# A change to a kernel

A Trainium2 kernel in raw Bass. Each change is traced through the code before it is run; then its result is given, and at the end why.

## The inputs

From the reference program:

~~~python
kernel_name = 'mk_rec_standalone_d1_rec_r8_85f9b7'
~~~

The reference program's inputs, by name, type and shape:

~~~text
r_sequence_ids: int32 [2048, 200]
r_retrieved_indices: int32 [2048, 50]
L0_rec_item_embeddings: float32 [12500, 512]
L0_rec_W_rec: float32 [512, 512]
L0_rec_b_rec: float32 [512]
L0_rec_gate_W: float32 [512, 1024]
L0_rec_gate_b: float32 [512]
L0_rec_proj_W: float32 [12500, 512]
L0_rec_proj_b: float32 [12500]
~~~

## The kernel

This version passes the check below. Parts that the changes do not touch are left out, as marked.

~~~python
from collections import deque
from contextlib import ExitStack
import concourse.bass as bass
from concourse import mybir
F32 = mybir.dt.float32
F16 = mybir.dt.float16
I32 = mybir.dt.int32
U8 = mybir.dt.uint8
ALU = mybir.AluOpType
ACT = mybir.ActivationFunctionType
AX = mybir.AxisListType
P = 128
G = 512
KH = 4
H = 512
QUAD = 4
UNIT = 8
RING = 6
# ... lines 19 to 22 left out
LANES = 2
LANE = 4
# ... lines 25 to 28 left out
ROW_SLOTS = 3
BANKS = 5
COUNT_BANKS = 3
# ... lines 32 to 42 stand in the diff
        self.seq_len, self.top_k = seq_len, top_k
        self.users, self.items, self.hidden = users, items, hidden
        self.low_seq = seq_len - P
        self.chunks = -(-items // P)
        self.pairs = self.chunks // 2
        self.groups = users // G
        self.blocks = users // P
        self.quads = G // QUAD
        self.units = G // UNIT
        self.width = next(n for n in range(512, 0, -1) if items % n == 0)
        self.strips = items // self.width
# ... lines 54 to 56 left out
        assert self.groups == 4 and self.rounds * SLOT == top_k
        assert self.items + self.copies - 1 <= self.chunks * P
        self.place_batches()
    def quads_by(self, i, half=1):
# ... lines 61 to 63 left out
    def place_batches(self):
# ... lines 65 to 74 left out
        done = 0
# ... lines 76 to 97 left out
def pooling_program(nc, pl, ids, ret_ids, emb, w_rec_t, b_rec, w_gate_t, b_gate, proj_t, proj_b,
                    emb_parts, pool_dram, ret_dram, out):
    NQ, NP, NG, NB, K = pl.chunks, pl.pairs, pl.groups, pl.blocks, pl.top_k
    NS, W = pl.strips, pl.width
    GROUP_BLOCKS = G // P
# ... lines 103 to 106 left out
        return sum(1 for turn, j in STEPS if turn <= t)
    def group_of_step(t, j):
        return j // GROUP_BLOCKS if t < NS else t // NS + 1
    with ExitStack() as scope:
        def sem(name):
            return scope.enter_context(nc.semaphore(name))
        def sb(name, shape, dt):
            return scope.enter_context(nc.sbuf_tensor(name, shape, dt))
        counts = sb("counts", [P, 2 * NQ * G], U8)
        ring = sb("ring", [P, RING * 2 * 2 * H], F16)
        mid = sb("mid", [P, STAGE * 4096 + CVT * 2048], U8)
        keys = sb("keys", [P, 12288 + 2 * 8 * NQ * 2 * 2], U8)
        row_hots_t = sb("row_hots", [P, 2 * 8 * P * 2], F16)
# ... lines 120 to 124 left out
        ones_f = sb("ones_f", [P, P], F32)
        identity = sb("identity", [P, P], F32)
        b_rec_t = sb("b_rec_t", [P, KH], F32)
        b_gate_t = sb("b_gate_t", [P, KH], F32)
        norm = sb("norm", [P, NORM], F32)
        small = sb("small", [P, 4], F32)
        expo = sb("expo", [P, 1], I32)
# ... lines 132 to 134 left out
        strip_sq = sb("strip_sq", [P, NS], F32)
        strip_scale = sb("strip_scale", [P, NS], F32)
        strip_unscale = sb("strip_unscale", [P, NS], F32)
        out_scale = sb("out_scale", [P, 2, 2], F32)
        def part_of(tile, at, bytes_, dt):
            return tile[:, at:at + bytes_].bitcast(dt)
        counts_v = counts[:].rearrange("p (t c u) -> p t c u", t=2, c=NQ)
        ring_v = ring[:].rearrange("p (s c t h) -> p s c t h", s=RING, c=2, t=2)
        stage = part_of(mid, 0, STAGE * 4096, F32).rearrange("p (s c h) -> p s c h", s=STAGE, c=2)
        cvt = part_of(mid, STAGE * 4096, CVT * 2048, F16).rearrange("p (s c u) -> p s c u", s=CVT, c=2)
        pool_out = part_of(mid, 0, 8192, F32).rearrange("p (m u) -> p m u", m=KH)
        raw = part_of(keys, 0, 4096, I32)
        chunk_of = part_of(keys, 4096, 4096, F32)
        clamped = part_of(keys, 4096, 4096, I32)
        row_key = part_of(keys, 8192, 2048, F16)
# ... lines 150 to 155 stand in the diff
        scratch_at = side + 3 * NORM_CHUNKS * H * 4
        wrapped = part_of(counts, scratch_at, NB * K * 4, F32)
        chunk_i = part_of(counts, scratch_at + NB * K * 4, NB * K * 4, I32)
# ... lines 159 to 170 stand in the diff
        parts_at = side + 2 * SW * 4
        strip_parts = part_of(counts, parts_at, 2 * 2 * SW * 2, F16).rearrange("p (s t k w) -> p s t k w", s=2, t=2, k=KH)
        square_junk = part_of(counts, parts_at, 2 * SW * 4, F32).rearrange("p (s k w) -> p s k w", s=2, k=KH)
        bias_at = parts_at + 2 * 2 * SW * 2
        bias = part_of(counts, bias_at, 2 * W * 4, F32).rearrange("p (s w) -> p s w", s=2)
        strip_pairs = -(-(2 * SW * 4) // (2 * G))
        bias_pairs = -(-(bias_at + 2 * W * 4 - side) // (2 * G))
# ... lines 178 to 180 left out
        slots.append(part_of(mid, 8192, 4096, F32).rearrange("p (a h) -> p a h", a=SLOT))
        slots += [part_of(counts, slots_at + 4096 * a, 4096, F32).rearrange("p (a h) -> p a h", a=SLOT) for a in range(3)]
        assert slots_at + 3 * 4096 <= 2 * NQ * G
        rows = ring[:, 0:ROW_SLOTS * ROWS * W * 2].bitcast(F32).rearrange("p (s v w) -> p s v w", s=ROW_SLOTS, v=ROWS)
        fused = [part_of(area, 0, 2 * KH * 2 * G * 2, F16).rearrange("p (t k u) -> p t k u", t=2, k=KH)
                 for area in (keys, mid)]
        pooled_ps = scope.enter_context(nc.psum_tensor("pooled_ps", [P, KH, 512], F32))
        count_ps = scope.enter_context(nc.psum_tensor("count_ps", [P, COUNT_BANKS, 512], F32))
        spare_ps = scope.enter_context(nc.psum_tensor("spare_ps", [P, 512], F32))
        dense_ps = [count_ps[:, 0], count_ps[:, 1]]
# ... lines 191 to 224 left out
        rec_in = sem("rec_in")
        gate_in = sem("gate_in")
        pool_in = sem("pool_in")
# ... lines 228 to 233 stand in the diff
        fused_summed = sem("fused_summed")
        fused_scaled = sem("fused_scaled")
        fused_high = sem("fused_high")
        fused_low = sem("fused_low")
# ... lines 238 to 241 left out
        strip_scaled = sem("strip_scaled")
# ... lines 243 to 247 left out
        def wait_pair(eng, p):
            g, i = divmod(p, NP)
            if i == NP - 1:
                eng.wait_ge(pooled_done, KH * (g + 1))
# ... lines 252 to 274 left out
        def _(sp):
            def load_ids(g):
                if g > 0:
                    sp.wait_ge(ids_ready, g)
                sp.dma_start(raw, ids[:, g]).then_inc(ids_in, 16)
            def load_stage(i):
                sp.dma_start(stage[:, i % STAGE], table[:, 2 * i:2 * i + 2]).then_inc(stage_in[i % STAGE], 16)
            def store_parts(i):
                sp.wait_ge(low_made, i + 1)
                sp.dma_start(parts[:, 2 * i:2 * i + 2], ring_v[:, i % RING]).then_inc(ring_stored[i % RING], 16)
            def load_parts(p):
                i = p % NP
                wait_pair(sp, p - RING)
                if p - RING < NP:
                    sp.wait_ge(ring_stored[p % RING], 16 * ((p - RING) // RING + 1))
                sp.wait_ge(ring_stored[i % RING], 16 * (i // RING + 1))
                sp.dma_start(ring_v[:, p % RING], parts[:, 2 * i:2 * i + 2]).then_inc(ring_in[p % RING], 16)
            def store_pool(g):
                sp.wait_ge(pooled_moved, KH * (g + 1))
                sp.dma_start(pool_dram[g], pool_out).then_inc(pool_stored, 16)
# ... lines 295 to 301 stand in the diff
                if t >= 2:
                    sp.wait_ge(strip_low, t - 1)
                sp.dma_start(strip[:, t % 2], proj[:, :, c * W:(c + 1) * W]).then_inc(strip_in[t % 2], 16)
            def load_bias(t):
                c = t % NS
                if t >= 2:
                    sp.wait_ge(logits_moved, ended(t - 2))
                sp.dma_start(bias[:, t % 2], proj_b.rearrange("(a n) -> a n", a=1)[:, c * W:(c + 1) * W]
                             .broadcast_to((P, W))).then_inc(bias_in[t % 2], 16)
            load_ids(0)
            sp.dma_start(ret_rows[:], ret_ids).then_inc(ret_ids_in, 16)
            sp.dma_start(b_rec_t[:], b_rec).then_inc(biases_in, 16)
            sp.dma_start(b_gate_t[:], b_gate).then_inc(biases_in, 16)
            for n in range(NORM):
                if n >= 3:
                    sp.wait_ge(norm_squared, n - 2)
# ... lines 318 to 329 left out
            for g in range(1, NG):
                for i in range(NP):
                    load_parts(g * NP + i)
                    if i == 12:
                        store_pool(g - 1)
# ... lines 335 to 347 stand in the diff
                            load_strip(0)
                            load_strip(1)
            sp.wait_ge(cvt_made, (NG - 1) * NP + bias_pairs)
            load_bias(0)
            load_pool(2)
            store_pool(NG - 1)
# ... lines 354 to 360 stand in the diff
        @block0.gpsimd
        def _(pool):
            source = emb.rearrange("p (c h) -> (p c) h", h=H)
            def column(block, n):
                return bass.IndirectOffsetOnAxis(ret_rows[:, block * K + n:block * K + n + 1], 0)
            def gather_batch(block, r):
                group = pl.group_of[block, r]
                event = pl.freed_by[block, r]
                if event is not None:
                    kind = event[0]
                    if kind == "low":
                        pool.wait_ge(low_made, NP)
                    elif kind == "cvt":
                        pool.wait_ge(cvt_made, NG * NP)
# ... lines 375 to 388 left out
            def gather_lane(block, turn):
                lane = block if block < LANES else 0
                for n in range(turn * LANE, min(turn * LANE + LANE, K)):
                    a = n % LANE
                    to, landed = gathered[:, lane * LANE + a], sum_in[lane][a]
                    if turn == 0:
                        pool.indirect_dma_start(to, None, source, column(block, n)).then_inc(landed, 16)
                    else:
                        pool.wait_ge(landed, lane_landed(block, a) - 16 * len(range(a, K, LANE)) + 16 * turn)
                        pool.indirect_dma_start(to, None, source, column(block, n), compute_op=ALU.add).then_inc(landed, 16)
# ... lines 399 to 415 left out
            def load_ret(g):
                assert stored >= 4 * g + 4
                for block in range(4 * g, 4 * g + 4):
                    wait_ret_stored(pool, block)
# ... lines 420 to 426 stand in the diff
                if index == 3:
                    store_lane(0)
# ... lines 429 to 459 left out
        def _(dve):
# ... lines 461 to 489 left out
            def split_low(i):
                dve.wait_ge(high_made, i + 1)
                dve.scalar_tensor_tensor(ring_v[:, i % RING, :, 1, :], stage[:, i % STAGE], small[:, 1:2],
                                         ring_v[:, i % RING, :, 0, :], ALU.mult, ALU.subtract).then_inc(low_made, 1)
# ... lines 494 to 502 left out
            def move_pooled(g):
                if g > 0:
                    dve.wait_ge(pool_stored, 16 * g)
                for m in range(KH):
                    dve.wait_ge(pooled_done, KH * g + m + 1)
                    dve.tensor_tensor(pool_out[:, m], pooled_ps[:, m], recip[:], ALU.mult).then_inc(pooled_moved, 1)
            def finish_lane(block):
                at = (block if block < LANES else 0) * LANE
                for a in range(LANE):
                    dve.wait_ge(sum_in[at // LANE][a], lane_landed(block, a))
                dve.tensor_tensor(gathered[:, at:at + 2], gathered[:, at:at + 2], gathered[:, at + 2:at + 4], ALU.add)
                dve.drain()
                dve.tensor_tensor(gathered[:, at], gathered[:, at], gathered[:, at + 1], ALU.add).then_inc(lane_made, 1)
# ... lines 516 to 527 left out
            def mix(g):
                dve.wait_ge(dense_moved, 12 * (g + 1))
# ... lines 530 to 533 left out
                dve.drain().then_inc(gate_used, 1)
                dve.tensor_tensor(user_t, user_t, ret_t, ALU.add).then_inc(fused_made, 1)
            def scale_fused(g):
# ... lines 537 to 540 left out
                dve.drain().then_inc(fused_scaled, 1)
            def fused_part(g, part):
                return fused[g // 2][:, part, :, (g % 2) * G:(g % 2 + 1) * G]
            def low_fused(g):
                dve.wait_ge(fused_high, g + 1)
                dve.scalar_tensor_tensor(fused_part(g, 1), user_t, fused_scale[:, g:g + 1], fused_part(g, 0),
                                         ALU.mult, ALU.subtract).then_inc(fused_low, 1)
            def scale_strip(c):
                dve.wait_ge(strip_summed, c + 1)
                dve.drain()
                scale_from_squares(dve, spare_ps[:, c % 2:c % 2 + 1], expo[:], strip_scale[:, c:c + 1],
                                   strip_unscale[:, c:c + 1])
                dve.drain().then_inc(strip_scaled, 1)
            def low_strip(t):
                c = t % NS
                dve.wait_ge(strip_high, t + 1)
                dve.scalar_tensor_tensor(strip_parts[:, t % 2, 1], strip[:, t % 2], strip_scale[:, c:c + 1],
                                         strip_parts[:, t % 2, 0], ALU.mult, ALU.subtract).then_inc(strip_low, 1)
            def scale_out(t):
                c = t % NS
                first, last = (0, 2) if t < NS else (t // NS + 1, t // NS + 2)
# ... lines 562 to 574 stand in the diff
            dve.tensor_scalar(last_row_i, last_row_i, pl.copies - 1, None, ALU.bitwise_and)
            dve.drain()
            dve.tensor_scalar(last_row, last_row_i, float(pl.items - 1), None, ALU.add)
# ... lines 578 to 580 left out
            def make_ret_rows(first, last):
                at = slice(first * K, last * K)
                dve.tensor_scalar(wrapped[:, at], ret_rows[:, at], 0.0, float(pl.items), ALU.is_lt, ALU.mult)
                dve.drain()
                dve.tensor_tensor(wrapped[:, at], wrapped[:, at], ret_rows[:, at], ALU.add)
                dve.drain()
                dve.tensor_scalar(ret_rows[:, at], wrapped[:, at], 0.0, last_row, ALU.max, ALU.min)
# ... lines 588 to 611 left out
            for g in range(NG):
# ... lines 613 to 616 left out
                for i in range(NP):
# ... lines 618 to 623 left out
                    if g + 1 < NG:
# ... lines 625 to 627 left out
                    if g == 0 and i + 3 < NP:
                        split_low(i + 3)
                    before = adds_by_pass(g, i - 1) if i > 0 else adds_by_pass(g - 1, NP - 1)
# ... lines 631 to 637 stand in the diff
                            low_strip(0)
                if g + 2 < NG:
                    prepare_ids(g + 2)
                    make_hots((g + 2) * pl.units)
                    make_hots((g + 2) * pl.units + 1)
            move_pooled(NG - 1)
# ... lines 644 to 646 left out
            for n, (t, j) in enumerate(STEPS):
# ... lines 648 to 653 left out
                dve.scalar_tensor_tensor(rows[:, r % ROW_SLOTS, v], logit_ps[n % BANKS][:, 0:W],
                                         out_scale[:, t % 2, j // GROUP_BLOCKS:j // GROUP_BLOCKS + 1], bias[:, t % 2],
                                         ALU.mult, ALU.add).then_inc(logits_moved, 1)
                if j == 1 and t + 1 < NS:
                    scale_strip(t + 1)
                if j == (3 if t < NS else 1) and t + 1 < TURNS:
                    low_strip(t + 1)
                    if (t + 1) % NS > 0:
                        scale_out(t + 1)
# ... lines 663 to 669 stand in the diff
                    dve.drain()
        @block0.scalar
        def _(act):
            def move_quad(q):
                g, k = divmod(q, pl.quads)
                act.wait_ge(quad_counted, q + 1)
                act.activation(counts_v[:, g % 2, :, k * QUAD:(k + 1) * QUAD],
                               count_ps[:, q % COUNT_BANKS, 0:QUAD * NQ].rearrange("p (u c) -> p c u", u=QUAD),
                               ACT.Copy).then_inc(quad_moved, 1)
            def square_norm(n):
                act.wait_ge(norm_in[n % 3], 16 * (n // 3 + 1))
                act.activation(norm_stage[:, n % 3], norm_stage[:, n % 3], ACT.Square, accum_out=norm[:, n:n + 1])\
                    .then_inc(norm_squared, 1)
            def split_high(i):
# ... lines 684 to 687 left out
                act.activation(ring_v[:, i % RING, :, 0, :], stage[:, i % STAGE], ACT.Copy, scale=small[:, 1:2])\
                    .then_inc(high_made, 1)
            def widen(p):
                g, i = divmod(p, NP)
                if i == 0:
                    act.wait_ge(quad_moved, (g + 1) * pl.quads)
# ... lines 694 to 716 stand in the diff
            def high_fused(g):
                act.wait_ge(fused_scaled, g + 1)
                if g == 0:
                    act.wait_ge(quad_counted, NG * pl.quads)
                    act.wait_ge(present_counted, NG)
                if g == 2:
                    act.wait_ge(pool_stored, 16 * NG)
# ... lines 724 to 737 stand in the diff
                if c >= 2:
                    act.wait_ge(logits_made, ended(c - 2))
                act.activation(square_junk[:, c % 2], strip[:, c % 2], ACT.Square, accum_out=strip_sq[:, c:c + 1])\
                    .then_inc(strip_squared, 1)
            def high_strip(t):
                c = t % NS
                act.wait_ge(strip_in[t % 2], 16 * (t // 2 + 1))
                act.wait_ge(strip_scaled, c + 1)
                if t >= 2:
                    act.wait_ge(logits_made, ended(t - 2))
                act.activation(strip_parts[:, t % 2, 0], strip[:, t % 2], ACT.Copy, scale=strip_scale[:, c:c + 1])\
                    .then_inc(strip_high, 1)
            def store_rows(r):
                t, j = STEPS[r * ROWS]
                c = t % NS
                first = group_of_step(t, j) * GROUP_BLOCKS
# ... lines 754 to 771 left out
            for g in range(NG):
                moved = 0
                for i in range(NP):
# ... lines 775 to 777 left out
                    if g + 1 < NG:
# ... lines 779 to 781 left out
                        if g == 0 and i + 3 < NP:
                            split_high(i + 3)
                        if i == NP - 1:
# ... lines 785 to 791 stand in the diff
                            act.wait_ge(cvt_made, NP * (NG - 1) + i)
                            high_strip(0)
# ... lines 794 to 800 stand in the diff
                    store_rows(n // ROWS - 1)
            store_rows(LAST // ROWS - 1)
# ... lines 803 to 805 left out
        def _(pe):
            def count_present(g):
# ... lines 808 to 810 left out
                asked = present[:].rearrange("p (k t v) -> p k t v", t=2, v=2)
                for part in range(2):
                    last = pe.matmul(spare_ps[:].rearrange("p (k v) -> p k v", v=2), ones_h[:], asked[:, :, part, :],
                                     start=(part == 0), stop=(part == 1))
                last.then_inc(present_counted, 1)
            def count_quad(q):
# ... lines 817 to 820 left out
                for u in range(QUAD):
                    pair, v = divmod(q % 2 * QUAD + u, 2)
                    to = count_ps[:, q % COUNT_BANKS, u * NQ:(u + 1) * NQ]
                    for part in range(2):
                        last = pe.matmul(to, row_hots[:, slot, pair * 2 + part, :, v],
                                         chunk_hots[:, slot, pair * 2 + part, :, v],
                                         start=(part == 0), stop=(part == 1))
                last.then_inc(quad_counted, 1)
            def pool_half(g, i, half):
# ... lines 830 to 836 left out
                for m in range(half * KH // 2, (half + 1) * KH // 2):
                    if i == 0 and g > 0:
                        pe.wait_ge(pooled_moved, KH * (g - 1) + m + 1)
                    for c in range(2):
                        for part in range(2):
                            last = pe.matmul(pooled_ps[:, m], ring_v[:, p % RING, c, part, m * P:(m + 1) * P],
                                             cvt[:, p % CVT, c], start=(i == 0 and c == 0 and part == 0),
                                             stop=(i == NP - 1 and c == 1 and part == 1))
                    if i == NP - 1:
# ... lines 846 to 895 stand in the diff
            def make_logits(n):
                t, j = STEPS[n]
# ... lines 898 to 900 left out
                if j % GROUP_BLOCKS == 0:
                    pe.wait_ge(fused_low, g + 1)
                if n == 0:
                    pe.wait_ge(pooled_moved, KH * NG)
# ... lines 905 to 907 left out
                for k in range(KH):
                    for at, (f, w) in enumerate(((0, 0), (0, 1), (1, 0))):
                        last = pe.matmul(logit_ps[n % BANKS][:, 0:W], fused[g // 2][:, f, k, at_user:at_user + P],
                                         strip_parts[:, t % 2, w, k, :],
                                         start=(k == 0 and at == 0), stop=(k == KH - 1 and at == 2))
                last.then_inc(logits_made, 1)
            pe.wait_ge(consts_made, 1)
            count_present(0)
            for q in range(pl.quads):
                count_quad(q)
                if q == 108:
                    pe.wait_ge(norm_squared, NORM)
                    pe.matmul(pooled_ps[:, 0, 0:NORM], ones_f[:], norm[:], start=True, stop=True)\
                        .then_inc(norm_summed, 1)
            for g in range(NG):
                counted = 0
                for i in range(NP):
                    if g == 0 and i == 0:
                        pe.wait_ge(scale_made, 1)
                    if g + 1 < NG and i == 10:
                        count_present(g + 1)
                    for half in range(2):
                        while g + 1 < NG and counted < pl.quads_by(i, half):
                            count_quad((g + 1) * pl.quads + counted)
# ... lines 932 to 945 stand in the diff
    dve.tensor_scalar(expo, expo, float(EXP_BIAS + 2), None, ALU.add)
    dve.drain()
    dve.tensor_scalar(expo, expo, 1, None, ALU.logical_shift_right)
    dve.drain()
    dve.tensor_scalar(expo, expo, -1.0, float(2 * EXP_BIAS + F16_TOP + 1), ALU.mult, ALU.add)
    dve.drain()
    dve.tensor_scalar(expo, expo, float(2 * EXP_BIAS - 1), None, ALU.min)
    dve.drain()
    dve.tensor_scalar(scale.bitcast(I32), expo, 23, None, ALU.logical_shift_left)
    dve.drain()
    dve.tensor_scalar(expo, expo, -1.0, float(2 * EXP_BIAS), ALU.mult, ALU.add)
    dve.drain()
    dve.tensor_scalar(unscale.bitcast(I32), expo, 23, None, ALU.logical_shift_left)
def kernel(r_sequence_ids, r_retrieved_indices, L0_rec_item_embeddings, L0_rec_W_rec, L0_rec_b_rec,
# ... lines 960 to 965 left out
    items, hidden = table.shape
# ... lines 967 to 993 left out
~~~

## The check

Each version is built for the chip and then run in the instruction-level simulator with its race detector on. The run must end, and the outputs must be finite and agree with the reference within bounds. A version can fail by a data race, a semaphore race, a deadlock, NaN or inf, wrong values, a read of memory that it has not written, or a refusal by the build. The simulator fills memory that was never written with NaN and refuses most reads of bytes that still belong to an earlier tile. The race detector takes semaphore waits and drains, with what follows from them, as order. Queue order serves between TensorE's matmuls and transposes, except in the row-tile case below; on another engine it does not order a compute instruction's write after an earlier compute instruction's read, whatever the distance. It also counts as data races, when nothing orders them, two engines on one PSUM bank and 32-partition quadrant, reads included; two matmuls from different row tiles of one tiling mode into one bank and quadrant; and two Pool instructions in which different Q7 cores both read or both write the same 16 partitions, the cores being counted from each operand's start partition. A wait on an engine's compute instruction covers its earlier compute instructions. Most reads of SBUF or PSUM bytes last written under another tensor's name are refused, padding included.

## Change 1, to the kernel above

~~~diff
--- before.py
+++ after.py
@@ -32,11 +32,23 @@
 ABSENT = 512.0
 F16_TOP = 14
 EXP_BIAS = 127
-PIECES_PASS = {0: (7, 8, 9, 10, 11, 12, 13, 14, 15, 16, 17, 18), 1: (28, 29, 30, 31, 33, 34, 35, 36, 37, 38, 39, 40)}
-PIECES_LOGITS = {2: (100, 102, 104, 106, 112, 113, 114, 115, 117, 119, 121, 123),
-                 3: (160, 162, 164, 166, 256, 257, 258, 259, 261, 263, 265, 267)}
-MIX_PASS, SUM_PASS, LOW_PASS = {0: 20, 1: 42}, {0: 23, 1: 45}, {0: 24, 1: 46}
-MIX_LOGITS, SUM_LOGITS, LOW_LOGITS = {2: 125, 3: 270}, {2: 130, 3: 275}, {2: 132, 3: 277}
+USER, TURN, GATE = range(3)
+FIRST_TURN = [(kind, m) for kind in (TURN, USER, GATE) for m in range(KH)]
+FIRST_USER = [(kind, m) for kind in (USER, TURN, GATE) for m in range(KH)]
+ORDER = {0: FIRST_TURN, 1: FIRST_TURN, 2: FIRST_USER, 3: FIRST_USER}
+PASS = {
+    0: dict(pool=10, pieces=(8, 9, 10, 11, 12, 13, 14, 15, 21, 22, 23, 24), square=16, sum=17, high=18, low=19,
+            mix=26, fsum=28, flow=29),
+    1: dict(pool=32, pieces=(33, 33, 34, 34, 35, 35, 36, 36, 42, 43, 44, 45), square=37, sum=38, high=39, low=40,
+            mix=46, fsum=48, flow=48),
+}
+LOGITS = {
+    2: dict(pool=96, pieces=(100, 102, 104, 106, 112, 113, 114, 115, 124, 126, 128, 130), square=117, sum=119, high=120,
+            low=122, mix=132, fsum=137, flow=139),
+    3: dict(pool=150, pieces=(152, 154, 156, 158, 256, 257, 258, 259, 268, 270, 272, 274), square=261, sum=263, high=264,
+            low=266, mix=276, fsum=281, flow=283),
+}
+WEIGHTS = dict(square=(3, 4), sum=5, high=(6, 7), low=(6, 7))
 ADDS_PASS = (0, 26, 52, 126)
 class Plan:
     def __init__(self, seq_len, top_k, users, items, hidden):
@@ -150,6 +162,7 @@
         chunk_key = part_of(keys, 10240, 2048, F16)
         chunk_hots = part_of(keys, 12288, 2 * 8 * NQ * 4, F16).rearrange("p (s k c v) -> p s k c v", s=2, k=8, v=2)
         row_hots = row_hots_t[:].rearrange("p (s k c v) -> p s k c v", s=2, k=8, v=2)
+        ret_high_t = sb("ret_high_part", [P, KH * G], F16)
         present = sb("present", [P, 2 * G], F16)
         side = 2 * NQ * G // 2
         norm_stage = part_of(counts, side, 3 * NORM_CHUNKS * H * 4, F32).rearrange("p (s n) -> p s n", s=3)
@@ -159,12 +172,27 @@
         columns_i = part_of(counts, scratch_at + 2 * NB * K * 4, P * 4, I32)
         last_row_i = part_of(counts, scratch_at + 2 * NB * K * 4 + P * 4, 4, I32)
         last_row = part_of(counts, scratch_at + 2 * NB * K * 4 + P * 4 + 4, 4, F32)
-        w_rec = part_of(counts, 0, 8192, F32).rearrange("p (k n) -> p k n", k=KH)
-        w_gate = part_of(counts, 8192, 16384, F32).rearrange("p (k n) -> p k n", k=2 * KH)
-        pool_t = part_of(counts, 24576, 8192, F32).rearrange("p (k u) -> p k u", k=KH)
-        gate_t = pool_t
+        w_rec = part_of(counts, 0, 8192, F16).rearrange("p (t k n) -> p t k n", t=2, k=KH)
+        w_gate = part_of(counts, 8192, 16384, F16).rearrange("p (t k n) -> p t k n", t=2, k=2 * KH)
+        pool_t = part_of(counts, 32768, 8192, F32).rearrange("p (k u) -> p k u", k=KH)
+        gate_t = row_hots_t[:].bitcast(F32).rearrange("p (k u) -> p k u", k=KH)
         user_t = part_of(counts, 32768, 8192, F32).rearrange("p (k u) -> p k u", k=KH)
         ret_t = part_of(counts, 40960, 8192, F32).rearrange("p (k u) -> p k u", k=KH)
+        user_parts = part_of(counts, 24576, 8192, F16).rearrange("p (t k u) -> p t k u", t=2, k=KH)
+        pool_parts = user_parts
+        user_junk = part_of(counts, 24576, 8192, F32).rearrange("p (k u) -> p k u", k=KH)
+        ret_high = ret_high_t[:].rearrange("p (k u) -> p k u", k=KH)
+        ret_low = [present[:].rearrange("p (k u) -> p k u", k=KH // 2),
+                   part_of(keys, 16384, 2048, F16).rearrange("p (k u) -> p k u", k=KH // 2)]
+        ret_junk = gate_t
+        few = part_of(keys, 16384 + 2048, 128, F32)
+        weight_sq, weight_scale, weight_unscale = few[:, 0:2], few[:, 2:4], few[:, 4:6]
+        user_unscale = few[:, 6:7]
+        both_sq, both_scale, gate_unscale = few[:, 8:16], few[:, 16:20], few[:, 20:24]
+        raw_rec = part_of(counts, 24576, 8192, F32).rearrange("p (k n) -> p k n", k=KH)
+        raw_gate = part_of(counts, 32768, 16384, F32).rearrange("p (k n) -> p k n", k=2 * KH)
+        w_rec_junk = part_of(counts, 0, 8192, F32).rearrange("p (k n) -> p k n", k=KH)
+        w_gate_junk = part_of(counts, 8192, 16384, F32).rearrange("p (k n) -> p k n", k=2 * KH)
         ret_raw = row_hots_t[:].bitcast(F32).rearrange("p (b h) -> p b h", b=4)
         SW = KH * W
         strip = part_of(counts, side, 2 * SW * 4, F32).rearrange("p (s k w) -> p s k w", s=2, k=KH)
@@ -228,6 +256,18 @@
         raw_in = sem("raw_in")
         dense_made = sem("dense_made")
         dense_moved = sem("dense_moved")
+        weight_squared = sem("weight_squared")
+        weight_summed = sem("weight_summed")
+        weight_scaled = sem("weight_scaled")
+        weight_high = sem("weight_high")
+        weight_low = sem("weight_low")
+        pool_high = sem("pool_high")
+        pool_low = sem("pool_low")
+        both_squared = sem("both_squared")
+        both_summed = sem("both_summed")
+        both_scaled = sem("both_scaled")
+        both_high = sem("both_high")
+        both_low = sem("both_low")
         gate_used = sem("gate_used")
         fused_made = sem("fused_made")
         fused_squared = sem("fused_squared")
@@ -295,7 +335,9 @@
             def load_pool(g):
                 sp.wait_ge(pool_stored, 16 * (g + 1))
                 if g > 0:
-                    sp.wait_ge(gate_used, g)
+                    sp.wait_ge(fused_low, g)
+                else:
+                    sp.wait_ge(weight_low, 2)
                 sp.dma_start(pool_t, pool_dram[g]).then_inc(pool_in, 16)
             def load_strip(t):
                 c = t % NS
@@ -335,13 +377,13 @@
                     if i == 20 and g == 1:
                         load_ids(3)
                     if g == NG - 1:
-                        if i == 5:
+                        if i == 4:
                             sp.wait_ge(cvt_made, (NG - 1) * NP)
-                            sp.dma_start(w_rec, w_rec_t.rearrange("(k p) n -> p k n", p=P)).then_inc(rec_in, 16)
+                            sp.dma_start(raw_rec, w_rec_t.rearrange("(k p) n -> p k n", p=P)).then_inc(rec_in, 16)
+                            sp.dma_start(raw_gate, w_gate_t.rearrange("(k p) n -> p k n", p=P)).then_inc(gate_in, 16)
+                        if i == 14:
                             load_pool(0)
-                        if i == 8:
-                            sp.dma_start(w_gate, w_gate_t.rearrange("(k p) n -> p k n", p=P)).then_inc(gate_in, 16)
-                        if i == 29:
+                        if i == 35:
                             load_pool(1)
                         if i == 34:
                             sp.wait_ge(cvt_made, (NG - 1) * NP + strip_pairs)
@@ -354,7 +396,7 @@
             for t in range(TURNS):
                 if t + 2 < TURNS:
                     load_strip(t + 2)
-                if t == 17:
+                if t == 18:
                     load_pool(3)
                 if t + 1 < TURNS:
                     load_bias(t + 1)
@@ -420,7 +462,7 @@
                 if g == 0:
                     pool.wait_ge(quad_counted, NG * pl.quads)
                 else:
-                    pool.wait_ge(dense_made, 12 * (g - 1) + 8)
+                    pool.wait_ge(gate_used, g)
                 pool.dma_start(ret_raw, ret_dram[:, 4 * g:4 * g + 4]).then_inc(raw_in, 16)
             stored = SUMMED
             for index, (block, r) in enumerate(pl.batches):
@@ -562,13 +604,60 @@
                 dve.drain()
                 dve.tensor_scalar(out_scale[:, t % 2, 0:last - first], fused_unscale[:, first:last],
                                   strip_unscale[:, c:c + 1], None, ALU.mult)
-            def dense_step(at, mix_at, sum_at, low_at):
-                for g in range(NG):
-                    if mix_at.get(g) == at:
+            def scale_weights():
+                dve.wait_ge(weight_summed, 1)
+                for w in range(2):
+                    dve.drain()
+                    scale_from_squares(dve, spare_ps[:, 8 + w:9 + w], expo[:], weight_scale[:, w:w + 1],
+                                       weight_unscale[:, w:w + 1])
+                dve.drain()
+                dve.tensor_scalar(user_unscale, weight_unscale[:, 0:1], small[:, 2:3], None, ALU.mult)
+                dve.drain().then_inc(weight_scaled, 1)
+            def low_weight(w):
+                raw_w, parts_w = ((raw_rec, w_rec), (raw_gate, w_gate))[w]
+                dve.wait_ge(weight_high, w + 1)
+                dve.scalar_tensor_tensor(parts_w[:, 1], raw_w, weight_scale[:, w:w + 1], parts_w[:, 0],
+                                         ALU.mult, ALU.subtract).then_inc(weight_low, 1)
+            def low_pool(g):
+                dve.wait_ge(pool_high, g + 1)
+                dve.scalar_tensor_tensor(pool_parts[:, 1], pool_t, small[:, 1:2], pool_parts[:, 0],
+                                         ALU.mult, ALU.subtract).then_inc(pool_low, 1)
+            def scale_both(g):
+                dve.wait_ge(both_summed, g + 1)
+                dve.drain()
+                scale_from_squares(dve, spare_ps[:, 10 + g:11 + g], expo[:], both_scale[:, g:g + 1],
+                                   gate_unscale[:, g:g + 1])
+                dve.drain()
+                dve.tensor_scalar(gate_unscale[:, g:g + 1], gate_unscale[:, g:g + 1], weight_unscale[:, 1:2], None, ALU.mult)
+                dve.drain().then_inc(both_scaled, 1)
+            def low_both(g):
+                dve.wait_ge(both_high, 2 * g + 1)
+                dve.scalar_tensor_tensor(user_parts[:, 1], user_t, both_scale[:, g:g + 1], user_parts[:, 0],
+                                         ALU.mult, ALU.subtract).then_inc(both_low, 1)
+                dve.wait_ge(both_high, 2 * g + 2)
+                for half in range(2):
+                    at = slice(half * KH // 2, (half + 1) * KH // 2)
+                    dve.scalar_tensor_tensor(ret_low[half], ret_t[:, at], both_scale[:, g:g + 1], ret_high[:, at],
+                                             ALU.mult, ALU.subtract).then_inc(both_low, 1)
+            def dense_step(at, places):
+                if places is PASS:
+                    if WEIGHTS["sum"] == at:
+                        scale_weights()
+                    for w in range(2):
+                        if WEIGHTS["low"][w] == at:
+                            low_weight(w)
+                for g, place in places.items():
+                    if place["pool"] == at:
+                        low_pool(g)
+                    if place["sum"] == at:
+                        scale_both(g)
+                    if place["low"] == at:
+                        low_both(g)
+                    if place["mix"] == at:
                         mix(g)
-                    if sum_at.get(g) == at:
+                    if place["fsum"] == at:
                         scale_fused(g)
-                    if low_at.get(g) == at:
+                    if place["flow"] == at:
                         low_fused(g)
             dve.wait_ge(columns_made, 1)
             dve.tensor_copy(pair_columns[:], columns_i.rearrange("p (c a) -> p c a", a=1).broadcast_to((P, P, 2)))
@@ -631,7 +720,7 @@
                     for k in range(before, adds_by_pass(g, i)):
                         add_batch(k)
                     if g == NG - 1:
-                        dense_step(i, MIX_PASS, SUM_PASS, LOW_PASS)
+                        dense_step(i, PASS)
                         if i == 38:
                             scale_strip(0)
                         if i == 42:
@@ -663,7 +752,7 @@
                         dve.drain()
                 for k in range(adds_by_block(n - 1), adds_by_block(n)):
                     add_batch(k)
-                dense_step(n, MIX_LOGITS, SUM_LOGITS, LOW_LOGITS)
+                dense_step(n, LOGITS)
                 if t + 1 in (NS, 2 * NS) and n + 1 == ended(t):
                     dve.drain()
                     scale_out(t + 1)
@@ -694,23 +783,49 @@
                 if p >= CVT:
                     wait_pair(act, p - CVT)
                 act.activation(cvt[:, p % CVT], counts_v[:, g % 2, 2 * i:2 * i + 2], ACT.Copy).then_inc(cvt_made, 1)
-            def move_dense(g, piece):
-                z = 12 * g + piece
+            def square_weight(w):
+                act.wait_ge((rec_in, gate_in)[w], 16)
+                act.activation((w_rec_junk, w_gate_junk)[w], (raw_rec, raw_gate)[w], ACT.Square,
+                               accum_out=weight_sq[:, w:w + 1]).then_inc(weight_squared, 1)
+            def high_weight(w):
+                act.wait_ge(weight_scaled, 1)
+                act.activation((w_rec, w_gate)[w][:, 0], (raw_rec, raw_gate)[w], ACT.Copy,
+                               scale=weight_scale[:, w:w + 1]).then_inc(weight_high, 1)
+            def high_pool(g):
+                act.wait_ge(pool_in, 16 * (g + 1))
+                if g == 0:
+                    act.wait_ge(weight_low, 2)
+                act.activation(pool_parts[:, 0], pool_t, ACT.Copy, scale=small[:, 1:2]).then_inc(pool_high, 1)
+            def move_dense(g, s):
+                z = 12 * g + s
+                kind, m = ORDER[g][s]
+                source = dense_ps[s % 2]
                 act.wait_ge(dense_made, z + 1)
-                m = piece % KH
-                source = dense_ps[piece % 2]
-                if piece < 4:
+                if kind == USER:
                     if g > 0:
                         act.wait_ge(fused_low, g)
-                    if z == 0:
+                    else:
                         act.wait_ge(biases_in, 32)
-                    act.activation(user_t[:, m], source, ACT.Identity, bias=b_rec_t[:, m:m + 1]).then_inc(dense_moved, 1)
-                elif piece < 8:
+                    act.activation(user_t[:, m], source, ACT.Identity, scale=user_unscale,
+                                   bias=b_rec_t[:, m:m + 1]).then_inc(dense_moved, 1)
+                elif kind == TURN:
                     if g > 0:
                         act.wait_ge(fused_made, g)
+                    else:
+                        act.wait_ge(weight_low, 2)
                     act.activation(ret_t[:, m], source, ACT.Copy, scale=1.0 / K).then_inc(dense_moved, 1)
                 else:
-                    act.activation(gate_t[:, m], source, ACT.Sigmoid, bias=b_gate_t[:, m:m + 1]).then_inc(dense_moved, 1)
+                    act.activation(gate_t[:, m], source, ACT.Sigmoid, scale=gate_unscale[:, g:g + 1],
+                                   bias=b_gate_t[:, m:m + 1]).then_inc(dense_moved, 1)
+            def square_both(g):
+                act.wait_ge(dense_moved, 12 * g + 8)
+                act.activation(user_junk, user_t, ACT.Square, accum_out=both_sq[:, 2 * g:2 * g + 1])
+                act.activation(ret_junk, ret_t, ACT.Square, accum_out=both_sq[:, 2 * g + 1:2 * g + 2])\
+                    .then_inc(both_squared, 1)
+            def high_both(g):
+                act.wait_ge(both_scaled, g + 1)
+                act.activation(user_parts[:, 0], user_t, ACT.Copy, scale=both_scale[:, g:g + 1]).then_inc(both_high, 1)
+                act.activation(ret_high, ret_t, ACT.Copy, scale=both_scale[:, g:g + 1]).then_inc(both_high, 1)
             def square_fused(g):
                 act.wait_ge(fused_made, g + 1)
                 act.activation(ret_t, user_t, ACT.Square, accum_out=fused_sq[:, g:g + 1]).then_inc(fused_squared, 1)
@@ -724,14 +839,26 @@
                     act.wait_ge(added, pl.mid_until)
                 act.activation(fused[g // 2][:, 0, :, (g % 2) * G:(g % 2 + 1) * G], user_t, ACT.Copy,
                                scale=fused_scale[:, g:g + 1]).then_inc(fused_high, 1)
-            def dense_step(at, pieces, mix_at, sum_at):
-                for g in range(NG):
+            def dense_step(at, places):
+                if places is PASS:
+                    for w in range(2):
+                        if WEIGHTS["square"][w] == at:
+                            square_weight(w)
+                        if WEIGHTS["high"][w] == at:
+                            high_weight(w)
+                for g, place in places.items():
+                    if place["pool"] == at:
+                        high_pool(g)
                     for piece in range(12):
-                        if g in pieces and pieces[g][piece] == at:
+                        if place["pieces"][piece] == at:
                             move_dense(g, piece)
-                    if mix_at.get(g) == at:
+                    if place["square"] == at:
+                        square_both(g)
+                    if place["high"] == at:
+                        high_both(g)
+                    if place["mix"] == at:
                         square_fused(g)
-                    if sum_at.get(g) == at:
+                    if place["fsum"] == at:
                         high_fused(g)
             def square_strip(c):
                 act.wait_ge(strip_in[c % 2], 16 * (c // 2 + 1))
@@ -785,7 +912,7 @@
                             widen(p + 1)
                             widen(p + 2)
                     else:
-                        dense_step(i, PIECES_PASS, MIX_PASS, SUM_PASS)
+                        dense_step(i, PASS)
                         if i == 34:
                             square_strip(0)
                         if i == 38:
@@ -794,7 +921,7 @@
             for n, (t, j) in enumerate(STEPS):
                 if j == 0 and t + 1 < NS:
                     square_strip(t + 1)
-                dense_step(n, PIECES_LOGITS, MIX_LOGITS, SUM_LOGITS)
+                dense_step(n, LOGITS)
                 if j == (2 if t < NS else 0) and t + 1 < TURNS:
                     high_strip(t + 1)
                 if n >= ROWS + 2 and n % ROWS == 2:
@@ -846,50 +973,74 @@
                         last.then_inc(pooled_done, 1)
                 if i < NP - 1 and half == 1:
                     last.then_inc(pair_pooled, 1)
-            def dense_piece(g, piece):
-                z = 12 * g + piece
-                m = piece % KH
-                to = dense_ps[piece % 2]
+            def split_products(to, weights, high, low, m, first, last):
+                for k in range(KH):
+                    for at, (w, x) in enumerate(((0, high[k]), (0, low[k]), (1, high[k]))):
+                        done = pe.matmul(to, weights[:, w, k, m * P:(m + 1) * P], x,
+                                         start=(first and k == 0 and at == 0), stop=(last and k == KH - 1 and at == 2))
+                return done
+            def dense_piece(g, s):
+                z = 12 * g + s
+                kind, m = ORDER[g][s]
+                to = dense_ps[s % 2]
                 if z >= 2:
                     pe.wait_ge(dense_moved, z - 1)
-                if piece < 4:
-                    pe.wait_ge(rec_in, 16)
-                    pe.wait_ge(pool_in, 16 * (g + 1))
-                    for k in range(KH):
-                        last = pe.matmul(to, w_rec[:, k, m * P:(m + 1) * P], pool_t[:, k],
-                                         start=(k == 0), stop=(k == KH - 1))
-                elif piece < 8:
+                if kind == USER:
+                    pe.wait_ge(weight_low, 2)
+                    pe.wait_ge(pool_low, g + 1)
+                    high, low = ([pool_parts[:, t, k] for k in range(KH)] for t in range(2))
+                    last = split_products(to, w_rec, high, low, m, True, True)
+                elif kind == TURN:
                     pe.wait_ge(raw_in, 16 * (g + 1))
                     for b in range(4):
                         last = pe.transpose(to[:, b * P:(b + 1) * P], ret_raw[:, b, m * P:(m + 1) * P], identity[:])
                 else:
-                    pe.wait_ge(gate_in, 16)
-                    pe.wait_ge(dense_moved, 12 * g + 8)
-                    for k in range(2 * KH):
-                        last = pe.matmul(to, w_gate[:, k, m * P:(m + 1) * P],
-                                         user_t[:, k] if k < KH else ret_t[:, k - KH],
-                                         start=(k == 0), stop=(k == 2 * KH - 1))
+                    pe.wait_ge(both_low, 3 * g + 3)
+                    high, low = ([user_parts[:, t, k] for k in range(KH)] for t in range(2))
+                    split_products(to, w_gate[:, :, 0:KH], high, low, m, True, False)
+                    high, low = [ret_high[:, k] for k in range(KH)], [ret_low[k // 2][:, k % 2] for k in range(KH)]
+                    last = split_products(to, w_gate[:, :, KH:2 * KH], high, low, m, False, True)
                 last.then_inc(dense_made, 1)
-            def wait_sums_read(strips, groups):
+            sums_made = {"weight": 0, "both": 0, "fused": 0, "strip": 0}
+            def wait_sums_read(kind):
                 pe.wait_ge(recip_made, NG)
-                if strips > 0:
-                    pe.wait_ge(strip_scaled, strips)
-                if groups > 0:
-                    pe.wait_ge(fused_scaled, groups)
+                if sums_made["weight"] > 0:
+                    pe.wait_ge(weight_scaled, sums_made["weight"])
+                if sums_made["both"] > 0:
+                    pe.wait_ge(both_scaled, sums_made["both"])
+                if sums_made["fused"] > 0:
+                    pe.wait_ge(fused_scaled, sums_made["fused"])
+                if sums_made["strip"] > 0:
+                    pe.wait_ge(strip_scaled, sums_made["strip"])
+                sums_made[kind] += 1
+            def sum_weights():
+                wait_sums_read("weight")
+                pe.wait_ge(weight_squared, 2)
+                pe.matmul(spare_ps[:, 8:10], ones_f[:], weight_sq, start=True, stop=True).then_inc(weight_summed, 1)
+            def sum_both(g):
+                wait_sums_read("both")
+                pe.wait_ge(both_squared, g + 1)
+                pe.matmul(spare_ps[:, 10 + g:11 + g], ones_f[:], both_sq[:, 2 * g:2 * g + 1], start=True, stop=False)
+                pe.matmul(spare_ps[:, 10 + g:11 + g], ones_f[:], both_sq[:, 2 * g + 1:2 * g + 2], start=False, stop=True)\
+                    .then_inc(both_summed, 1)
             def sum_fused(g):
-                wait_sums_read((0, 1, 18, 25)[g], g)
+                wait_sums_read("fused")
                 pe.wait_ge(fused_squared, g + 1)
                 pe.matmul(spare_ps[:, 4 + g:5 + g], ones_f[:], fused_sq[:, g:g + 1], start=True, stop=True)\
                     .then_inc(fused_summed, 1)
-            def dense_step(at, pieces, sum_at):
-                for g in range(NG):
+            def dense_step(at, places):
+                if places is PASS and WEIGHTS["sum"] == at:
+                    sum_weights()
+                for g, place in places.items():
                     for piece in range(12):
-                        if g in pieces and pieces[g][piece] == at:
+                        if place["pieces"][piece] == at:
                             dense_piece(g, piece)
-                    if sum_at.get(g) == at:
+                    if place["sum"] == at:
+                        sum_both(g)
+                    if place["fsum"] == at:
                         sum_fused(g)
             def sum_strip(c):
-                wait_sums_read(c, 1 if c == 0 else 2 if c < 18 else 3)
+                wait_sums_read("strip")
                 pe.wait_ge(strip_squared, c + 1)
                 pe.matmul(spare_ps[:, c % 2:c % 2 + 1], ones_f[:], strip_sq[:, c:c + 1], start=True, stop=True)\
                     .then_inc(strip_summed, 1)
@@ -932,14 +1083,14 @@
                             counted += 1
                         pool_half(g, i, half)
                     if g == NG - 1:
-                        dense_step(i, PIECES_PASS, SUM_PASS)
+                        dense_step(i, PASS)
                         if i == 36:
                             sum_strip(0)
             for n, (t, j) in enumerate(STEPS):
                 make_logits(n)
                 if j == 1 and t + 1 < NS:
                     sum_strip(t + 1)
-                dense_step(n, PIECES_LOGITS, SUM_LOGITS)
+                dense_step(n, LOGITS)
 def scale_from_squares(dve, squares, expo, scale, unscale):
     dve.tensor_scalar(expo, squares.bitcast(I32), 23, None, ALU.logical_shift_right)
     dve.drain()
~~~

### Trace

1. The hunks, in order.
 - Schedules: `PASS`, `LOGITS`, `WEIGHTS` and `ORDER` replace the step constants.
 - Buffers: `ret_high_part` adds 4096 bytes per partition. `w_rec`/`w_gate` become F16 pairs in `counts` 0..24576. `user_parts` sits at 24576..32768, `pool_t` moves to 32768 and `gate_t` to `row_hots`. `few` sits at `keys` 18432, and `ret_low` uses `present` and `keys` 16384.
 - Twelve semaphores are added, from `weight_squared` to `both_low`.
 - SP: raw weights load at i=4, `load_pool(0)` at 14, `load_pool(1)` at 35, `load_pool(3)` at t=18.
 - Pool: `load_ret` waits `gate_used`.
 - DVE: `scale_weights`, `low_weight`, `low_pool`, `scale_both`, `low_both`, and a new `dense_step` with its two calls.
 - ACT: squares and high halves for weights, pool and both; `move_dense` follows `ORDER`.
 - PE: `split_products`, new `dense_piece`, `sum_weights`, `sum_both`, and `wait_sums_read` counting through `sums_made` (bank `spare_ps`).

2. Sizes. The old `wait_sums_read((0, 1, 18, 25)[g], g)` puts 25 strips before step 275. Step `flow=48` needs NP ≥ 49. With NQ = 98, `keys` holds 12288 + 2·8·98·4 = 18560 bytes and `few` ends at 18432 + 128 = 18560. Half of `counts` is 98·512 = 50176, and `ret_t` ends at 49152. Both fit for NQ of at least 98. The total SBUF sum cannot be formed, because several allocations are left out.

3. Weight load and overwrites. Is the `t=0` half of `counts` still being read when `raw_rec` lands? SP runs `sp.wait_ge(cvt_made, (NG - 1) * NP)` first, which covers every widening of groups 0 to 2. ACT then writes `w_rec_junk` only after `rec_in` or `gate_in`, so its own earlier reads are ordered through SP. `few` lies over the tail of `chunk_hots`. ACT had to see all quads counted before `widen` in the last pass (`quad_moved, (g + 1) * pl.quads`), so PE has finished those reads. The question closes there.

4. `pool_t` over `raw_gate`. `load_pool(0)` waits `weight_low` 2, after both raw weights have been read. `high_pool(0)` writes 24576.. over `raw_rec` and also waits `weight_low` 2. `user_t` shares bytes with `pool_t`. A USER move waits `dense_made`, whose PE piece waited `pool_low, g + 1`, and DVE's low pass is the last reader of `pool_t`. The later load waits `fused_low, g`. Closed.

5. `gate_t`, `ret_junk` and `ret_raw` share `row_hots`. `square_both(g)` waits `dense_moved, 12 * g + 8`, so all four TURN transposes have been read whichever order is used. `load_ret(g)` waits `gate_used` g, which `mix(g-1)` posts from a drain. Where `load_ret` is called among the batches is left out, so its effect on the gather queue cannot be traced.

6. Early waits in the last pass. Can ACT at i=10 wait for ever on `pool_in` when SP issues that load at i=14? SP's `load_parts(3NP+14)` waits pair 3NP+8 through `wait_pair(sp, p - RING)` with RING 6. PE pools pair 8 before `dense_step(8)`. That pair needs nothing printed from ACT step 10 or later; the exact widen position is left out, but the first two pairs are widened ahead at the end of pass 2. No cycle follows from the printed lines.

7. Operand legality. `sum_both` accumulates two [P,1] columns into `spare_ps[:, 10 + g]`, the first with `start=True` and the second with `start=False`, with no matmul to that bank between them. The Trainium skill's page on PSUM says that a starting matmul clears status bits over the bank, not data. Sums in other columns keep their values. `split_products` uses F16 for both operands, and 512 F32 columns fill one bank. Legal.

8. `spare_ps` guards in the last pass. Every sum calls `wait_sums_read`, which waits for all sums issued so far to be scaled by DVE. On PE the order is:
 - i=5 `sum_weights`: no earlier sum.
 - i=17 `sum_both(0)`: waits `weight_scaled` 1. DVE's `scale_weights` is at i=5.
 - i=28 `sum_fused(0)`: waits `both_scaled` 1. DVE has it at i=17.
 - i=36 `sum_strip(0)`: waits `weight_scaled` 1, `both_scaled` 1, `fused_scaled` 1. DVE's `scale_fused(0)` is at 28. Then `sums_made["strip"]` becomes 1.
 - i=38 `sum_both(1)`: waits `weight_scaled` 1, `both_scaled` 1, `fused_scaled` 1 and `strip_scaled` 1.

9. Who posts `strip_scaled` 1? Only `scale_strip`, through `dve.drain().then_inc(strip_scaled, 1)`. On DVE the last pass reads:
 `dense_step(i, PASS)`
 `if i == 38:`
 `    scale_strip(0)`
 At i=38 `dense_step` runs first. `PASS[1]` holds `sum=38`, so `if place["sum"] == at: scale_both(g)` runs `scale_both(1)`, whose first line is `dve.wait_ge(both_summed, 2)`.

10. Can `both_summed` reach 2 another way? It is incremented only on the second matmul of `sum_both`. Group 0 gives 1 at i=17. Group 1 gives 2 at PE i=38, but PE first stands at `pe.wait_ge(strip_scaled, sums_made["strip"])` with value 1. So PE waits for `scale_strip(0)`, which is behind `scale_both(1)` in DVE's stream. DVE waits for `both_summed` 2, which is behind PE's wait. Each engine carries out its own stream's waits in order, so neither can pass.

11. Could an earlier `scale_strip(0)` break this? The block `if i == 38: scale_strip(0)` is the printed call for strip 0, and the other printed calls are `scale_strip(t + 1)` in the logits loop. The old version had no dense sum at i=38: its first sums were at 23 and 45, with the strip sum at 36 scaled at 38. There `sum_fused(1)` at 45 waited for strip 1 and DVE had already scaled it. The new `sum=38` for group 1 is what falls inside the window between PE 36 and DVE 38.

12. Rest of the schedule, briefly. PE i=48 `sum_fused(1)` needs `both_scaled` 2 and is stuck behind the cycle. In the logits steps, `sum_both(2)` at 119 (t=14, j=7) follows `sum_strip(15)`, made at step 113 and scaled by DVE at the same step, so that place would be sound. At 263 and 281 all 25 strips have long been scaled.

13. Weighing. The cycle at i=38 of the last pass holds on every schedule, since it depends only on instruction order and counts. Nothing printed before i=38 shows a race or an unwritten read. The unknown SBUF total is the only rival, and it shows no evidence of overflow. The forecast is a deadlock between PE, waiting on `strip_scaled`, and DVE, waiting on `both_summed`.

Verdict before the run: it deadlocks (chance of passing: 3 in 100).

### Result

The version deadlocked.

~~~text
DeadlockException: Deadlock detected!
simulate(): machine quiescent with 17 timeline(s) still parked — deadlock:
  core 0 I-19184: parked on SemWait { wait: SyncWait { sync_type: semaphore, id: 199, ant_name: Some("strip_scaled"), wait_mode: sem_ge_imm, wait_value: Some(1), wait_reg: None }, receive_overhead_ns: 12 }
  core 0 I-2714: parked on SemWait { wait: SyncWait { sync_type: semaphore, id: 158, ant_name: Some("added"), wait_mode: sem_ge_imm, wait_value: Some(114), wait_reg: None }, receive_overhead_ns: 8 }
  core 0 I-5478: parked on SemWait { wait: SyncWait { sync_type: semaphore, id: 182, ant_name: Some("both_summed"), wait_mode: sem_ge_imm, wait_value: Some(2), wait_reg: None }, receive_overhead_ns: 11 }
  core 0 I-688: parked on SemWait { wait: SyncWait { sync_type: semaphore, id: 135, ant_name: Some("pair_pooled"), wait_mode: sem_ge_imm, wait_value: Some(184), wait_reg: None }, receive_overhead_ns: 0 }
  core 0 I-9701: parked on SemWait { wait: SyncWait { sync_type: semaphore, id: 199, ant_name: Some("strip_scaled"), wait_mode: sem_ge_imm, wait_value: Some(1), wait_reg: None }, receive_overhead_ns: 8 }
[cut]
~~~

## Trying a fix

Steps 8 to 10 found this cycle. The message, cut after five timelines, shows `strip_scaled` 1 twice, matching PE's `sum_both(1)` and likely ACT's `high_strip(0)`, and `both_summed` 2, DVE's `scale_both(1)`. Running `scale_strip(0)` one step earlier restores PE's summing order and keeps the new schedule.

~~~diff
--- before.py
+++ after.py
@@ -722,5 +722,5 @@
                     if g == NG - 1:
                         dense_step(i, PASS)
-                        if i == 38:
+                        if i == 37:
                             scale_strip(0)
                         if i == 42:
~~~

At i=37 DVE waits only for `strip_summed` 1, which PE posts at 36 from the square ACT takes at 34; `strip_scaled` 1 then precedes `scale_both(1)`, so PE passes 38. No space or count changes. In the logits loop PE and DVE both take strip before dense, so the slip does not recur. The risk is a hidden second fault after 38: the left-out place of `load_ret(2)`, now waiting `gate_used` 2, or an unseen race. Chance of passing: 73 in 100.

The patched version passed the check.

The run confirms that `scale_strip(0)` at i=37 breaks the cycle and that nothing later in this check fails; the patched version was not run on a chip. The patch cures the fault and keeps every line of the change. It gives up one loop step of slack between PE's strip sum and DVE's wait for it. The printed code shows no second place to mend. The message names no engine, so giving the second `strip_scaled` wait to ACT is an inference, from the printed call of `high_strip(0)` at i=38. That DVE waits for nothing but `strip_summed` 1 at i=37 rested on left-out lines: the body of `add_batch`, which DVE may call earlier in the same loop trip, is not printed.

## Why change 1 failed

The rule comes from the code: two engines deadlock when each one's wait sits ahead of the increment that the other needs. Before the change the call at i=38 was safe, because the next dense sum was at 45. A chip would hang too; the Trainium skill's page on debugging hangs lists unsatisfiable semaphore waits as a cause.

The trace in hindsight. Steps 8 to 10 decided it, and they hold: the guard's count, DVE's order within the loop trip, and the sole poster of the second dense sum.

Step 2 could not form the SBUF total. The run reached the simulator, so the build found the space. Step 5 left the place of `load_ret` open, and step 6 rested partly on the unprinted widen position. The patched version passed, which settles both for the simulator only. Step 11 says that the old `sum_fused(1)` waited for strip 1; the guard's 1 is a count, and the strip it covers is strip 0.

To carry over. When a guard waits for every earlier sum and a new sum is scheduled, check that the consumer engine finishes each already issued sum before it waits for the new one. Include calls placed after the shared step function in the same loop trip.
